# Edge phase: query table kept resident in SBUF, sharing the aggregate buffer at a two-bucket offset, in place of per-unit query loads

A Trainium2 kernel in raw Bass, reviewed for correctness before it was run.

## The reference

~~~python
import numpy as np
import jax
import jax.numpy as jnp
def _softmax(x, axis=-1):
    return jax.nn.softmax(x, axis=axis)
def _gelu(x):
    return jax.nn.gelu(x, approximate=True)
def _silu(x):
    return jax.nn.silu(x)
def _sigmoid(x):
    return jax.nn.sigmoid(x)
def _layernorm(x, axis=-1, eps=1e-05):
    m = jnp.mean(x, axis=axis, keepdims=True)
    v = jnp.var(x, axis=axis, keepdims=True)
    return (x - m) / jnp.sqrt(v + eps)
def _scatter_add(tgt, idx, src, axis=0):
    return tgt.at[idx].add(src)
def _segment_sum(src, seg, n):
    return jax.ops.segment_sum(src, seg, n)
kernel_name = 'mk_gnn_preln_d1_gnn_r8_3e21d9'
def setup_inputs(seed: int=0):
    np.random.seed(seed)
    _w = jnp.asarray
    def _rec_inputs():
        import jax
        import jax.numpy as jnp
        _gk = jax.random.key(seed)
        x = -8.776e-05 + 1 * jax.random.normal(jax.random.fold_in(_gk, 1), (12500, 256), jnp.float32)
        _s = jax.random.randint(jax.random.fold_in(_gk, 2), (100000,), 0, 12500, jnp.int32)
        _d = jax.random.randint(jax.random.fold_in(_gk, 3), (100000,), 0, 12500, jnp.int32)
        _loop = jnp.arange(12500, dtype=jnp.int32)
        src = jnp.concatenate([_s, _d, _loop])
        dst = jnp.concatenate([_d, _s, _loop])
        _o = jnp.argsort(dst, stable=True)
        src = src[_o]
        dst = dst[_o]
        edge_attr_64 = jax.random.uniform(jax.random.fold_in(_gk, 11), (212500, 64), jnp.float32, 0.0, 1)
        edge_weight = jax.random.uniform(jax.random.fold_in(_gk, 13), (212500,), jnp.float32, 0.0, 0.999995)
        return (x, src, dst, edge_attr_64, edge_weight)
    x, src, dst, edge_attr_64, edge_weight = _rec_inputs()
    def _L0_gnn_setup():
        import jax, jax.numpy as jnp
        import numpy as np
        N = 2500
        E = 30000
        H = 256
        NH = 8
        HD = H // NH
        NRBF = 64
        EPS = 1e-05
        key = jax.random.key(seed)
        ks = jax.random.split(key, 20)
        s = 0.05
        return {'x': jax.random.normal(ks[0], (N, H), jnp.float32), 'edge_index': jax.random.randint(ks[1], (2, E), 0, N, dtype=jnp.int64), 'rbf': jax.random.uniform(ks[2], (E, NRBF), jnp.float32), 'cutoff': jax.random.uniform(ks[3], (E,), jnp.float32), 'w1': jax.random.normal(ks[4], (NRBF, H), jnp.float32) * s, 'b1': jnp.zeros((H,), jnp.float32), 'w2': jax.random.normal(ks[5], (H, H), jnp.float32) * s, 'b2': jnp.zeros((H,), jnp.float32), 'ln_w': jnp.ones((H,), jnp.float32), 'ln_b': jnp.zeros((H,), jnp.float32), 'wq': jax.random.normal(ks[6], (H, H), jnp.float32) * s, 'bq': jnp.zeros((H,), jnp.float32), 'wk': jax.random.normal(ks[7], (H, H), jnp.float32) * s, 'bk': jnp.zeros((H,), jnp.float32), 'wv': jax.random.normal(ks[8], (H, H), jnp.float32) * s, 'bv': jnp.zeros((H,), jnp.float32), 'wo': jax.random.normal(ks[9], (H, H), jnp.float32) * s, 'bo': jnp.zeros((H,), jnp.float32), 'gate': jnp.array([0.1], jnp.float32)}
    _L0_gnn_all = _L0_gnn_setup()
    _L0_gnn_in = {k: v for k, v in _L0_gnn_all.items() if k in ('w1', 'b1', 'w2', 'b2', 'ln_w', 'ln_b', 'wq', 'bq', 'wk', 'bk', 'wv', 'bv', 'wo', 'bo', 'gate')}
    del _L0_gnn_all
    return {'x': x, 'src': src, 'dst': dst, 'edge_attr_64': edge_attr_64, 'edge_weight': edge_weight, 'L0_gnn_w1': _L0_gnn_in['w1'], 'L0_gnn_b1': _L0_gnn_in['b1'], 'L0_gnn_w2': _L0_gnn_in['w2'], 'L0_gnn_b2': _L0_gnn_in['b2'], 'L0_gnn_ln_w': _L0_gnn_in['ln_w'], 'L0_gnn_ln_b': _L0_gnn_in['ln_b'], 'L0_gnn_wq': _L0_gnn_in['wq'], 'L0_gnn_bq': _L0_gnn_in['bq'], 'L0_gnn_wk': _L0_gnn_in['wk'], 'L0_gnn_bk': _L0_gnn_in['bk'], 'L0_gnn_wv': _L0_gnn_in['wv'], 'L0_gnn_bv': _L0_gnn_in['bv'], 'L0_gnn_wo': _L0_gnn_in['wo'], 'L0_gnn_bo': _L0_gnn_in['bo'], 'L0_gnn_gate': _L0_gnn_in['gate']}
def reference(x, src, dst, edge_attr_64, edge_weight, L0_gnn_w1, L0_gnn_b1, L0_gnn_w2, L0_gnn_b2, L0_gnn_ln_w, L0_gnn_ln_b, L0_gnn_wq, L0_gnn_bq, L0_gnn_wk, L0_gnn_bk, L0_gnn_wv, L0_gnn_bv, L0_gnn_wo, L0_gnn_bo, L0_gnn_gate):
    import jax
    import jax.numpy as jnp
    def _L0_gnn_ref(x, edge_index, rbf, cutoff, w1, b1, w2, b2, ln_w, ln_b, wq, bq, wk, bk, wv, bv, wo, bo, gate):
        import jax, jax.numpy as jnp
        import numpy as np
        N = 2500
        E = 30000
        H = 256
        NH = 8
        HD = H // NH
        NRBF = 64
        EPS = 1e-05
        row, col = (edge_index[0], edge_index[1])
        n = x.shape[0]
        mu = jnp.mean(x, axis=-1, keepdims=True)
        var = jnp.mean((x - mu) ** 2, axis=-1, keepdims=True)
        xn = (x - mu) * jax.lax.rsqrt(var + EPS) * ln_w + ln_b
        w_phys = (jax.nn.silu(rbf @ w1 + b1) @ w2 + b2) * cutoff[:, None]
        msg_phys = xn[col] * w_phys
        Q = (xn @ wq + bq).reshape(n, NH, HD)
        K = (xn @ wk + bk).reshape(n, NH, HD)
        V = (xn @ wv + bv).reshape(n, NH, HD)
        q_e, k_e, v_e = (Q[row], K[col], V[col])
        scores = jnp.sum(q_e * k_e, axis=-1) / np.sqrt(HD)
        scores = scores * cutoff[:, None]
        attn = jax.nn.softmax(scores, axis=1)
        msg_attn = (attn[..., None] * v_e).reshape(-1, H)
        combined = msg_phys + gate * msg_attn
        aggr = jax.ops.segment_sum(combined, row, num_segments=n)
        return x + aggr @ wo + bo
    edge_index = jnp.stack([src, dst])
    h = jnp.maximum(_layernorm(x, axis=-1), 0.0)
    x = x + _L0_gnn_ref(h, edge_index, edge_attr_64, edge_weight, L0_gnn_w1, L0_gnn_b1, L0_gnn_w2, L0_gnn_b2, L0_gnn_ln_w, L0_gnn_ln_b, L0_gnn_wq, L0_gnn_bq, L0_gnn_wk, L0_gnn_bk, L0_gnn_wv, L0_gnn_bv, L0_gnn_wo, L0_gnn_bo, L0_gnn_gate)
    return x
_drawn_inputs = setup_inputs
def setup_inputs(seed=0):
    import zlib
    import numpy as np
    out = dict(_drawn_inputs(seed))
    spreads = {'L0_gnn_b1': (0.0, 0.1),
     'L0_gnn_b2': (0.0, 0.1),
     'L0_gnn_ln_w': (1.0, 0.2),
     'L0_gnn_ln_b': (0.0, 0.1),
     'L0_gnn_bq': (0.0, 2.0),
     'L0_gnn_bk': (0.0, 0.8),
     'L0_gnn_bv': (0.0, 0.742),
     'L0_gnn_bo': (0.0, 0.1)}
    factors = {'L0_gnn_wq': 6.642, 'L0_gnn_wk': 6.664}
    for name, (base, spread) in spreads.items():
        noise = np.random.default_rng([zlib.crc32(name.encode()), seed]).standard_normal(out[name].shape)
        drawn = base * np.exp(spread * noise) if base else spread * noise
        out[name] = jnp.asarray(drawn.astype(out[name].dtype))
    for name, factor in factors.items():
        out[name] = (out[name] * factor).astype(out[name].dtype)
    return out
~~~

## The kernel before

This version passed the check below.

Parts that the change does not touch are left out, as marked.

~~~python
from contextlib import ExitStack
import concourse.bass as bass
from concourse import mybir
F32 = mybir.dt.float32
BF16 = mybir.dt.bfloat16
I16 = mybir.dt.int16
I32 = mybir.dt.int32
ALU = mybir.AluOpType
ACT = mybir.ActivationFunctionType
AX_X = mybir.AxisListType.X
P = 128
N = 12500
E = 212500
H = 256
NH, HD = 8, 32
NRBF = 64
EPS = 1e-5
BUCKETS = -(-N // P)
NPAD = BUCKETS * P
LAST_ROWS = N - (BUCKETS - 1) * P
SHIFT = 7
COLS = E // P
TAIL = E - COLS * P
GC = 8
GROUPS = -(-(COLS + 1) // GC)
CPAD = GROUPS * GC
BODY = 16
BODIES = GROUPS // BODY
LASTG = GROUPS - 1
LASTC = COLS - LASTG * GC
RING = 4
NOBUCKET = 200
CHUNKS = ((0, 1), (1, 3), (3, 7), (7, 11), (11, 13))
TMAX = 512
IDS = BUCKETS + 2
VBUCKETS = 46
NB = 9
BATCHES = -(-BUCKETS // NB)
LASTB = BUCKETS - (BATCHES - 1) * NB
TILE_SLOTS = (3, 4, 6, 7, 9, 10, 12, 13, 14)
UNIT = 2 * P
USHIFT = 8
DEPTH = 8
UNITS = -(-((E + BUCKETS * (UNIT - 1)) // UNIT) // DEPTH) * DEPTH
SLOTS = UNITS * UNIT
FULL = E // UNIT
REC = H + 4
R_CUT, R_DST, R_LOC = H, H + 1, H + 2
TAB = 3 * H
ZROWS = 16
ZPIECES = UNIT // ZROWS
KVDEPTH = 4
MDEPTH = 4
LAG = 3
NG = 7
NGROUPS = BUCKETS // NG
def build(nc, x, src, dst, rbf, weight, w1, b1, w2, b2, ln_w, ln_b, wq, bq, wk, bk, wv, bv, wo, bo, gate, out):
    recs = nc.dram_tensor("records", [SLOTS, REC], F32).ap()
    table = nc.dram_tensor("kvx_table", [NPAD, TAB], F32).ap()
    queries = nc.dram_tensor("query_table", [NPAD, H], F32).ap()
    base = nc.dram_tensor("x_plus_h", [NPAD, H], F32).ap()
    with ExitStack() as ctx:
        def sb(name, shape, dt, stack=ctx):
            return stack.enter_context(nc.sbuf_tensor(name, shape, dt))
        def sem(name):
            return ctx.enter_context(nc.semaphore(name))
        ident = sb("ident", [P, P], F32)
        ones_bf = sb("ones_bf", [P, P], BF16)
        iota1 = sb("iota1", [P, P], F32)
        wos = sb("wos", [P, 2, H], F32)
        bparts = sb("bparts", [3, 4 * H], BF16)
        unit_bucket = sb("unit_bucket", [1, UNITS], I32)
        lagged_bucket = sb("lagged_bucket", [1, UNITS + DEPTH], I32)
        BQ, BKV, BO = slice(0, H), slice(H, 3 * H), slice(3 * H, 4 * H)
        prep(nc, sem, x, src, dst, rbf, weight, w1, b1, w2, b2, ln_w, ln_b, wq, bq, wk, bk, wv, bv, wo, bo,
             gate, recs, table, queries, base, ident, ones_bf, iota1, wos, bparts, unit_bucket, lagged_bucket, BQ, BKV)
        aggr = sb("aggr", [P, BUCKETS, H], F32)
        edges(nc, sem, recs, table, queries, ident, iota1, unit_bucket, lagged_bucket, aggr)
        finish(nc, sem, base, out, ident, ones_bf, wos, bparts, aggr, BO)
def prep(nc, sem, x, src, dst, rbf, weight, w1, b1, w2, b2, ln_w, ln_b, wq, bq, wk, bk, wv, bv, wo, bo,
         gate, recs, table, queries, base, ident, ones_bf, iota1, wos, bparts, unit_bucket, lagged_bucket, BQ, BKV):
    with ExitStack() as st:
        def sb(name, shape, dt=F32):
            return st.enter_context(nc.sbuf_tensor(name, shape, dt))
        def ps(name, shape, dt=F32):
            return st.enter_context(nc.psum_tensor(name, shape, dt))
# ... lines 87 to 162 left out
        NPAR = 16 * 17
        SEGMENTS = ((0, 1), (1, 2), (2, 3), (3, 7), (7, 9), (9, 10), (10, 11), (11, 12), (12, 13))
# ... lines 165 to 175 left out
        def _(sp):
# ... lines 177 to 192 left out
            sp.dma_start(recs[FULL * UNIT:, :].rearrange("(u n s) f -> u n (s f)", n=ZPIECES, s=ZROWS),
                         zero[0:UNITS - FULL, :].unsqueeze(1).to_broadcast([UNITS - FULL, ZPIECES, ZROWS * REC])).then_inc(s["zeros_stored"], 16)
            def load(g, q, turned):
                if turned is not None:
# ... lines 197 to 212 left out
        def _(pool):
# ... lines 214 to 216 left out
            pool.memset(rbf_in[:, RING - 1, :], 0.0).then_inc(s["filled"], 1)
            pool.iota(ids[:, :], [[1, IDS]], base=0, channel_multiplier=0, allow_small_or_imprecise_dtypes=True).then_inc(s["consts"], 1)
            pool.memset(zero, 0.0).then_inc(s["consts"], 1)
            pool.memset(ident[:, :], 0.0).then_inc(s["consts"], 1)
# ... lines 221 to 223 left out
            pool.memset(mhalf[:, :], -0.5).then_inc(s["consts"], 1)
            pool.iota(iota1[:, :], [[1, P]], base=1, channel_multiplier=0, allow_small_or_imprecise_dtypes=True).then_inc(s["consts"], 1)
            pool.iota(piece[:, :], [[1, ZPIECES]], base=0, channel_multiplier=0, allow_small_or_imprecise_dtypes=True).then_inc(s["consts"], 1)
            pool.iota(unit_no, [[1, UNITS]], base=0, channel_multiplier=0, allow_small_or_imprecise_dtypes=True).then_inc(s["consts"], 1)
            pool.wait_ge(s["consts"], 10)
            pool.affine_select(out=ident[:, :], in_=ident[:, :], compare_op=ALU.not_equal, fill=1.0, base=0,
# ... lines 230 to 268 left out
        def _(dve):
            steps = [0]
            def link(ins):
                steps[0] += 1
                ins.then_inc(s["v"], 1)
# ... lines 274 to 277 left out
            dve.tensor_copy(bucket[:], bucket_i).then_inc(s["bucket_ready"], 1)
            dve.tensor_scalar(cut[:, 0:BUCKETS], ids[:, 0:BUCKETS], -1.0, 0.5, ALU.mult, ALU.add).then_inc(s["bucket_ready"], 1)
            dve.memset(cut[:, BUCKETS:], 0.5 - BUCKETS).then_inc(s["bucket_ready"], 1)
            dve.memset(run[:], 0.0).then_inc(s["bucket_ready"], 1)
            dve.wait_ge(s["bucket_ready"], 4)
            def tally(b, q):
                dve.tensor_scalar(equal[:, q * CPAD:(q + 1) * CPAD], bucket[:], ids[:, bass.ds(b, 1)], 0.0, ALU.is_equal, ALU.add,
                                  accum_out=count[:, bass.ds(b, 1)]).then_inc(s["tallied"], 1)
            tally(0, 0)
            tally(1, 1)
# ... lines 288 to 291 left out
            dve.wait_ge(s["params_loaded"], NPAR)
            link(dve.tensor_copy(bias_p[:, 0, :], bias_f))
            link(dve.tensor_tensor(bias_r, bias_f, bias_p[:, 0, :], ALU.subtract))
            link(dve.tensor_copy(bias_p[:, 1, :], bias_r))
            link(dve.tensor_tensor(bias_p[:, 2, :], bias_r, bias_p[:, 1, :], ALU.subtract))
            link(dve.tensor_scalar(bias_f, bias_p[:, 0, :], ident[0:3, 0:1], None, ALU.mult))
            link(dve.scalar_tensor_tensor(bias_r, bias_p[:, 1, :], ident[0:3, 1:2], bias_f, ALU.mult, ALU.add))
            dve.scalar_tensor_tensor(bparts[:], bias_p[:, 2, :], ident[0:3, 2:3], bias_r, ALU.mult, ALU.add).then_inc(s["bias_done"], 1)
            dve.wait_ge(s["counted"], BUCKETS + 1 - VBUCKETS)
            link(dve.tensor_tensor(count[:, VBUCKETS:], above[:, VBUCKETS:BUCKETS], above[:, VBUCKETS + 1:], ALU.subtract))
            dve.tensor_scalar(count[:, VBUCKETS:], count[:, VBUCKETS:], 0.5, None, ALU.mult).then_inc(s["tallied"], 1)
            dve.wait_ge(s["totals"], 1)
            link(dve.tensor_scalar(units_i[:], kv_ps[:, 0:BUCKETS], float(UNIT - 1), None, ALU.add))
            link(dve.tensor_scalar(units_i[:], units_i[:], USHIFT, None, ALU.logical_shift_right))
            link(dve.tensor_copy(units_f[:], units_i[:]))
            dve.tensor_tensor_scan(end_f[:], units_f[:], zero98[:], 0.0, ALU.add, ALU.add).then_inc(s["unit_ready"], 1)
            dve.wait_ge(s["unit_ready"], 1)
            link(dve.tensor_tensor(units_f[:], end_f[:], units_f[:], ALU.subtract))
            link(dve.scalar_tensor_tensor(run[:, 0:BUCKETS], units_f[:], float(UNIT), tq_ps[:, 0:BUCKETS], ALU.mult, ALU.add))
            dve.wait_ge(s["ends_turned"], 1)
            link(dve.tensor_copy(end_col[:], cs_ps[0:BUCKETS, 0:1]))
            link(dve.tensor_scalar(last_unit[:], end_col[:], float(ZPIECES), -float(ZPIECES), ALU.mult, ALU.add))
            link(dve.tensor_scalar(last_unit[:], last_unit[:], 0.0, None, ALU.max))
            dve.tensor_scalar(last_piece[:], piece[0:BUCKETS, :], last_unit[:, 0:1], None, ALU.add).then_inc(s["ends_ready"], 1)
            link(dve.tensor_scalar(src_i, src_i, P - 1, None, ALU.bitwise_and))
            dve.tensor_scalar(meta[:, :, 2], src_i, 1.0, 1.0, ALU.mult, ALU.add).then_inc(s["meta_ready"], 1)
            dve.tensor_scalar(unit_no, unit_no, end_col[:, 0:1], None, ALU.is_ge).then_inc(s["unit_ready"], 1)
            def compare(b, m, chunk, nth):
# ... lines 320 to 322 left out
                c0, T = lo * BODY * GC, (hi - lo) * BODY * GC
                dve.tensor_scalar(eq[:, m, 0:T], bucket[:, c0:c0 + T], ids[:, bass.ds(b, 1)], None, ALU.is_equal).then_inc(s["compared"], 1)
            def count_up(b, m, chunk, nth):
                lo, hi = CHUNKS[chunk]
                T = (hi - lo) * BODY * GC
                dve.wait_ge(s["compared"], nth + 1)
                if not (isinstance(nth, int) and nth == 0):
                    dve.wait_ge(s["settled"], nth)
                dve.tensor_tensor_scan(cs_ps[:, 0:T], eq[:, m, 0:T], eq[:, m, 0:T], run[:, bass.ds(b, 1)], ALU.add, ALU.max).then_inc(s["scanned"], 1)
            def settle(b, m, chunk, nth):
                lo, hi = CHUNKS[chunk]
# ... lines 334 to 336 left out
                dve.copy_predicated(pos[:, c0:c0 + T], eq[:, m, 0:T].bitcast(I16), cs_ps[:, 0:T])
                dve.tensor_copy(run[:, bass.ds(b, 1)], cs_ps[:, T - 1:T]).then_inc(s["settled"], 1)
            def first_chunk(j):
                for m in range(7):
# ... lines 341 to 344 left out
            first_chunk(0)
            with dve.Fori(1, BUCKETS // 7) as j:
                first_chunk(j)
            HU = UNITS // 2
            dve.wait_ge(s["units_found"], 1)
            for k, of in enumerate((kv_ps, tq_ps)):
                dve.tensor_scalar(unit_bucket[:, k * HU:(k + 1) * HU], of[0:1, 0:HU], float(BUCKETS - 1), None, ALU.min)
                dve.tensor_scalar(lagged_bucket[:, LAG + k * HU:LAG + (k + 1) * HU], of[0:1, 0:HU], float(BUCKETS - 1), None, ALU.min)
            dve.memset(lagged_bucket[:, 0:LAG], 0)
            dve.memset(lagged_bucket[:, LAG + UNITS:], 0).then_inc(s["unit_ready"], 1)
            dve.wait_ge(s["params_loaded"], NPAR)
            def statistics(of, i, lo, h, a, b):
                n = tiles_of(lo)
                for t in range(a, b):
                    dve.bn_stats(stats[:, t, :], of[:, t, :]).then_inc(s["stats_done"], 1)
                if b < n:
                    return
                before = i * (2 * NB) + h * n
                dve.wait_ge(s["stats_done"], before + n)
# ... lines 364 to 366 left out
                dve.wait_ge(s["aggregated"], before + n)
                dve.tensor_scalar(ve[:, h, 0:n], mv[:, h, 0:n, 1], EPS, None, ALU.add).then_inc(s["ve_done"], 1)
            def normaliser(i, lo, h):
                n = tiles_of(lo)
# ... lines 371 to 375 left out
                dve.wait_ge(s["small"], c + 2)
                dve.tensor_scalar(r2[:, h, 0:n], r2[:, h, 0:n], -0.5, 1.5, ALU.mult, ALU.add).then_inc(s["small"], 1)
                dve.wait_ge(s["small"], c + 3)
                dve.tensor_tensor(rs[:, h, 0:n], r0[:, h, 0:n], r2[:, h, 0:n], ALU.mult).then_inc(s["small"], 1)
                dve.wait_ge(s["small"], c + 4)
                dve.scalar_tensor_tensor(nb[:, h, 0:n], mv[:, h, 0:n, 0], -1.0, rs[:, h, 0:n], ALU.mult, ALU.mult).then_inc(s["small"], 1)
            def prepare(i, lo, k):
                n = tiles_of(lo)
                if k == 0:
                    dve.wait_ge(s["x_loaded"], i * 16 + 16 if lo < BATCHES - 1 else i * 16 + 32)
                    statistics(xg, i, lo, 0, 0, 5)
                if k == 1:
# ... lines 388 to 395 left out
                if k == 10:
                    dve.tensor_tensor(xg[:, 0:n], xg[:, 0:n], hg[:, 0:n], ALU.add).then_inc(s["base_done"], 1)
                if k == 14:
                    normaliser(i, lo, 1)
            def finish_xn(i, lo, k):
                n = tiles_of(lo - 1)
                if k == 0:
                    dve.wait_ge(s["z_done"], i * NB if lo < BATCHES else BUCKETS)
                    dve.tensor_tensor(hg[:, 0:n], hg[:, 0:n], lnw_b[:].unsqueeze(1).to_broadcast([P, n, H]), ALU.mult).then_inc(s["lnw_done"], 1)
                if k == 2:
                    dve.wait_ge(s["lnw_done"], i)
                    if lo > 1:
                        dve.wait_ge(s["table_stored"], i * 16 - 16)
                    dve.tensor_tensor(kvx[:, 0:n, 2 * H:3 * H], hg[:, 0:n], lnb_b[:].unsqueeze(1).to_broadcast([P, n, H]), ALU.add).then_inc(s["xn_done"], 1)
            def body(i, lo):
                chunk = next((c + 1 for c, (a, b) in enumerate(CHUNKS) if a <= lo < b), None)
# ... lines 412 to 415 left out
                for k in range(BODY):
# ... lines 417 to 422 left out
                    for j in range(4):
# ... lines 424 to 426 left out
                        dve.wait_ge(s["w_done"], g * 4 + j + 1)
                        dve.tensor_tensor(rows[:, q, 2 * j:2 * j + 2, 0:H], w_ps[j % 2][:], b2b[:].unsqueeze(1).to_broadcast([P, 2, H]), ALU.add).then_inc(s["w_out"], 1)
                        if 1 <= j <= len(mine):
                            settle(own + mine[j - 1], j - 1, chunk, done + mine[j - 1])
# ... lines 431 to 440 left out
        def _(pe):
            pe.wait_ge(s["tallied"], VBUCKETS + 1)
            pe.wait_ge(s["consts"], 12)
            pe.matmul(kv_ps[:, 0:BUCKETS], ones_f[:], count[:], start=True, stop=True)
            pe.matmul(tq_ps[:, 0:BUCKETS], tri_f[:], count[:], start=True, stop=True).then_inc(s["totals"], 1)
            pe.wait_ge(s["unit_ready"], 1)
            pe.transpose(cs_ps[0:BUCKETS, 0:P], end_f[:], ident[:]).then_inc(s["ends_turned"], 1)
            HU = UNITS // 2
# ... lines 449 to 453 left out
            def turn(g, k, i, final):
                pe.wait_ge(rbf_loaded[k % RING], 16 * (GROUPS // RING + 1) if final else (i * (BODY // RING) + k // RING) * 16 + 16)
                if not (isinstance(g, int) and g == 0):
                    pe.wait_ge(s["rT_out"], g)
# ... lines 458 to 530 left out
        def _(act):
# ... lines 532 to 543 left out
            def tally(b, q, n):
                if n is not None:
                    act.wait_ge(s["counted"], n)
                act.activation(tallied[:, q * CPAD:(q + 1) * CPAD], bucket[:], ACT.Sign, bias=cut[:, bass.ds(b, 1)],
                               accum_out=above[:, bass.ds(b, 1)]).then_inc(s["counted"], 1)
            for n in range(3):
                tally(VBUCKETS + n, n % 2, n - 1 if n >= 2 else None)
# ... lines 551 to 557 left out
            def evacuate(g, k):
                act.wait_ge(s["rbf_turned"], g + 1)
                if not (isinstance(g, int) and g < 2):
                    act.wait_ge(s["hid_done"], g * 2 - 2)
                act.activation(rT[:, k % 2, :], rT_ps[:], ACT.Copy).then_inc(s["rT_out"], 1)
            def silu(g, k, c):
                act.wait_ge(s["hid_done"], g * 2 + c + 1)
# ... lines 565 to 569 left out
            def place(g, k, i, lo):
# ... lines 571 to 573 left out
                act.activation(rows[:, q, :, H:REC], meta[:, bass.ds(g * GC, GC), :], ACT.Copy)
                act.activation(slot_i[:, q, :], pos[:, bass.ds(g * GC, GC)], ACT.Copy, bias=-1.0).then_inc(s["placed"], 1)
            def prepare(i, lo, k):
                n = tiles_of(lo)
# ... lines 578 to 596 left out
            def tables(i, lo, t):
# ... lines 598 to 601 left out
                act.activation(kvx[:, t, 0:H], kv_ps[:, 0:H], ACT.Copy)
                act.activation(kvx[:, t, H:2 * H], kv_ps[:, H:2 * H], ACT.Copy, scale=gate_b[:, 0:1]).then_inc(s["kv_out"], 1)
                act.wait_ge(s["q_done"], c + 1)
                act.activation(qf[:, t, :], tq_ps[:, H:2 * H], ACT.Copy).then_inc(s["q_out"], 1)
            def store(i, lo):
                n = tiles_of(lo - 1)
# ... lines 608 to 611 left out
                act.wait_ge(s["q_out"], c)
                act.dma_start(queries[to, :].rearrange("(t p) f -> p t f", p=P), qf[:, 0:n, :]).then_inc(s["q_stored"], 16)
            evacuate(0, 0)
            silu(0, 0, 0)
# ... lines 616 to 618 left out
            def body(i, lo):
# ... lines 620 to 623 left out
                for k in range(BODY):
# ... lines 625 to 634 left out
                    if t is not None:
                        act.wait_ge(s["xnt_ps"], (i - 1) * NB + t + 1)
                        act.activation(xnT[:].rearrange("p k e -> p (k e)"), tq_ps[:, 0:H], ACT.Copy).then_inc(s["xnt_sb"], 1)
                        tables(i, lo, t)
                    if lo < BATCHES:
# ... lines 640 to 645 left out
            act.wait_ge(s["q_stored"], 16 * BATCHES)
def edges(nc, sem, recs, table, queries, ident, iota1, unit_bucket, lagged_bucket, aggr):
    with ExitStack() as st:
        def sb(name, shape, dt=F32):
            return st.enter_context(nc.sbuf_tensor(name, shape, dt))
        def ps(name, shape, dt=F32):
            return st.enter_context(nc.psum_tensor(name, shape, dt))
        rec = sb("urec", [P, DEPTH, 2, REC])
        dst_i = sb("udst", [P, DEPTH, 2], I32)
        qt = sb("uq", [P, DEPTH, H])
        kvx = sb("ukvx", [P, KVDEPTH, 2, TAB])
        oh = sb("uonehot", [P, DEPTH, 2, P])
        ohc = sb("uonehot_cut", [P, DEPTH, 2, P])
        ohT = sb("uonehotT", [P, 2, 2, P])
        prod = sb("uprod", [P, 2, 2 * NH, HD])
        sc = sb("uscores", [P, 2, 2, NH])
        mx = sb("umax", [P, 2, 2])
        ex = sb("uexp", [P, 2, 2, NH])
        sm = sb("usum", [P, 2, 2])
# ... lines 665 to 667 left out
        turn_ps = [ps(f"turn_ps{k}", [P, 4, P]) for k in range(2)]
        q_ps = [ps(f"uq_ps{k}", [P, 2, H]) for k in range(2)]
        attn_ps = [ps(f"attn_ps{k}", [P, 512]) for k in range(2)]
        ag_ps = [ps(f"ag_ps{k}", [P, 512]) for k in range(2)]
        s = {n: sem("u_" + n) for n in (
            "zeroed", "dst_ready", "dst_waited", "select_waited", "onehot_ready", "cut_ready", "turned", "ohT_ready", "qe_done",
            "qk_done", "phys_done", "scored", "weighted", "max_done", "exp_ready", "recip_done", "attn_ready",
            "av_done", "ag_done", "ag_added")}
        rec_in = [sem(f"u_rec_in{k}") for k in range(DEPTH)]
        q_in = [sem(f"u_q_in{k}") for k in range(DEPTH)]
        kvx_in = [sem(f"u_kvx_in{k}") for k in range(KVDEPTH)]
        TURNS = UNITS // DEPTH
        GATHER_AHEAD, SELECT_AHEAD, TURN_AHEAD = 3, 4, 2
        ZSPLIT = 2 * BUCKETS // 5
        rec_v = recs.rearrange("(u p j) f -> u p j f", p=P, j=2)
        q_v = queries.rearrange("(b p) f -> b p f", p=P)
        def turns(eng, body):
            for k in range(DEPTH):
                body(k, k, 0, True, False)
            with eng.Fori(1, TURNS - 1) as i:
                for k in range(DEPTH):
                    body(i * DEPTH + k, k, i, False, False)
            for k in range(DEPTH):
                body((TURNS - 1) * DEPTH + k, k, TURNS - 1, False, True)
        def ahead(fn, n, u, k, i, first, last):
            if not (last and k + n >= DEPTH):
                fn(u + n, (k + n) % DEPTH, i + (k + n) // DEPTH, first and k + n < DEPTH)
        def behind(fn, n, u, k, i, first):
            if not (first and k < n):
                fn(u - n, (k - n) % DEPTH, i - (k < n), first)
        block = st.enter_context(nc.Block())
        @block.sync
        def _(sp):
            bucket_of = [None] * DEPTH
            def unit(u, k, i, first, last):
                if k == 0:
                    _, bucket_of[:] = nc.values_load_multi_w_load_instructions(
                        unit_bucket[0:1, bass.ds(u, DEPTH)], engines=[mybir.EngineType.SP], min_val=0, max_val=BUCKETS - 1)
                if not first:
                    sp.wait_ge(s["phys_done"], u - (DEPTH - 1))
                    sp.wait_ge(s["weighted"], u - (DEPTH - 1))
                    sp.wait_ge(s["cut_ready"], u - (DEPTH - 1))
                sp.dma_start(rec[:, k], rec_v[u] if isinstance(u, int) else rec_v[bass.ds(u, 1)].rearrange("a p j f -> p (a j) f")).then_inc(rec_in[k], 16)
                if not first:
                    sp.wait_ge(s["qe_done"], u - (DEPTH - 1))
                sp.dma_start(qt[:, k], q_v[bass.ds(bucket_of[k], 1)].rearrange("a p f -> p (a f)")).then_inc(q_in[k], 16)
            turns(sp, unit)
        @block.gpsimd
        def _(pool):
            def gather(u, k, i, first):
                if not (first and k < KVDEPTH):
                    pool.wait_ge(s["av_done"], u - (KVDEPTH - 1))
                    pool.wait_ge(s["phys_done"], u - (KVDEPTH - 1))
                pool.wait_ge(s["dst_ready"], u + 1)
                pool.sem_inc(s["dst_waited"], 1)
                for j in range(2):
                    pool.indirect_dma_start(kvx[:, k % KVDEPTH, j, :], None, table,
                                            bass.IndirectOffsetOnAxis(ap=dst_i[:, k, j:j + 1], axis=0)).then_inc(kvx_in[k % KVDEPTH], 16)
            def select(u, k, i, first):
                pool.wait_ge(rec_in[k], i * 16 + 16)
                if not first:
                    pool.wait_ge(s["ag_done"], u - (DEPTH - 1))
                pool.sem_inc(s["select_waited"], 1)
                for j in range(2):
                    m = pool.tensor_scalar(oh[:, k, j, :], iota1[:], rec[:, k, j, R_LOC:R_LOC + 1], None, ALU.is_equal)
                m.then_inc(s["onehot_ready"], 1)
            for k in range(GATHER_AHEAD):
                gather(k, k, 0, True)
            for k in range(SELECT_AHEAD):
                select(k, k, 0, True)
            pool.memset(aggr[:, 0:ZSPLIT, :], 0.0).then_inc(s["zeroed"], 1)
            def unit(u, k, i, first, last):
                ahead(gather, GATHER_AHEAD, u, k, i, first, last)
                ahead(select, SELECT_AHEAD, u, k, i, first, last)
            turns(pool, unit)
        @block.scalar
        def _(act):
            def destinations(u, k, i, first):
                act.wait_ge(rec_in[k], i * 16 + 16)
                act.activation(dst_i[:, k, :], rec[:, k, :, R_DST], ACT.Copy).then_inc(s["dst_ready"], 1)
            def evacuate(u, k, i, first):
                act.wait_ge(s["turned"], u + 1)
                if not (first and k < 2):
                    act.wait_ge(s["qe_done"], u - 1)
                act.activation(ohT[:, k % 2], turn_ps[k % 2][:, 0:2, :], ACT.Copy).then_inc(s["ohT_ready"], 1)
            def cut_off(u, k, i, first):
                act.wait_ge(s["onehot_ready"], u + 1)
                for j in range(2):
                    m = act.activation(ohc[:, k, j, :], oh[:, k, j, :], ACT.Copy, scale=rec[:, k, j, R_CUT:R_CUT + 1])
                m.then_inc(s["cut_ready"], 1)
            def exponent(u, k, i, first):
                q = k % 2
                act.wait_ge(s["max_done"], u + 1)
                if not (first and k < 2):
                    act.wait_ge(s["attn_ready"], u - 1)
                for j in range(2):
                    m = act.activation(ex[:, q, j, :], sc[:, q, j, :], ACT.Exp, bias=mx[:, q, j:j + 1], accum_out=sm[:, q, j:j + 1])
                m.then_inc(s["exp_ready"], 1)
            def keep(u, k, b):
                act.wait_ge(s["ag_done"], u + 1)
                act.activation(aggr[:, bass.ds(b, 1), :].rearrange("p a f -> p (a f)"), ag_ps[k % 2][:, 0:H], ACT.Copy).then_inc(s["ag_added"], 1)
            for k in range(SELECT_AHEAD):
                destinations(k, k, 0, True)
            bucket_of = [None] * DEPTH
            for k in range(TURN_AHEAD):
                evacuate(k, k, 0, True)
                cut_off(k, k, 0, True)
            def unit(u, k, i, first, last):
                if k == 0:
                    _, bucket_of[:] = nc.values_load_multi_w_load_instructions(
                        lagged_bucket[0:1, 0:DEPTH] if first else lagged_bucket[0:1, bass.ds(u, DEPTH)],
                        engines=[mybir.EngineType.Activation], min_val=0, max_val=BUCKETS - 1)
                ahead(evacuate, TURN_AHEAD, u, k, i, first, last)
                ahead(cut_off, TURN_AHEAD, u, k, i, first, last)
# ... lines 782 to 785 left out
            turns(act, unit)
            _, rest = nc.values_load_multi_w_load_instructions(lagged_bucket[0:1, UNITS:UNITS + DEPTH], engines=[mybir.EngineType.Activation], min_val=0, max_val=BUCKETS - 1)
            for n in range(LAG):
                keep(UNITS - LAG + n, DEPTH - LAG + n, rest[n])
        @block.tensor
        def _(pe):
            def turn(u, k, i, first):
                pe.wait_ge(s["onehot_ready"], u + 1)
                if not (first and k < 2):
                    pe.wait_ge(s["ohT_ready"], u - 1)
                for j in range(2):
                    m = pe.transpose(turn_ps[k % 2][:, j, :], oh[:, k, j, :], ident[:])
                m.then_inc(s["turned"], 1)
            def query(u, k, i, first):
                pe.wait_ge(s["ohT_ready"], u + 1)
                pe.wait_ge(q_in[k], i * 16 + 16)
                if not (first and k < 2):
                    pe.wait_ge(s["qk_done"], u - 1)
                for j in range(2):
                    m = pe.matmul(q_ps[k % 2][:, j, :], ohT[:, k % 2, j, :], qt[:, k, :], start=(j == 0), stop=True, skip_group_check=True)
                m.then_inc(s["qe_done"], 1)
            def aggregate(u, k, b, begin):
                pe.wait_ge(s["cut_ready"], u + 1)
                pe.wait_ge(s["phys_done"], u + 1)
                if not (begin and k < 2):
                    pe.wait_ge(s["ag_added"], u - 1)
                for j in range(2):
                    pe.matmul(ag_ps[k % 2][:, 0:H], ohc[:, k, j, :], phys[:, k % MDEPTH, j, :], start=(j == 0), stop=False)
                pe.wait_ge(s["av_done"], u + 1)
                for j in range(2):
                    pe.matmul(ag_ps[k % 2][:, 0:H], oh[:, k, j, :], av[:, k % MDEPTH, j, :], start=False, stop=False)
                if begin and k == 0:
                    pe.wait_ge(s["zeroed"], 2)
                else:
                    pe.wait_ge(s["ag_added"], u)
                pe.matmul(ag_ps[k % 2][:, 0:H], ident[:], aggr[:, bass.ds(b, 1), :].rearrange("p a f -> p (a f)"), start=False, stop=True).then_inc(s["ag_done"], 1)
            for k in range(TURN_AHEAD):
                turn(k, k, 0, True)
            query(0, 0, 0, True)
            bucket_of = [None] * DEPTH
            def unit(u, k, i, first, last):
                if k == 0:
                    _, bucket_of[:] = nc.values_load_multi_w_load_instructions(
                        lagged_bucket[0:1, 0:DEPTH] if first else lagged_bucket[0:1, bass.ds(u, DEPTH)],
                        engines=[mybir.EngineType.PE], min_val=0, max_val=BUCKETS - 1)
                ahead(turn, TURN_AHEAD, u, k, i, first, last)
                ahead(query, 1, u, k, i, first, last)
                if not (first and k < LAG):
                    aggregate(u - LAG, (k - LAG) % DEPTH, bucket_of[k], first)
            turns(pe, unit)
            _, rest = nc.values_load_multi_w_load_instructions(lagged_bucket[0:1, UNITS:UNITS + DEPTH], engines=[mybir.EngineType.PE], min_val=0, max_val=BUCKETS - 1)
            for n in range(LAG):
                aggregate(UNITS - LAG + n, DEPTH - LAG + n, rest[n], False)
        @block.vector
        def _(dve):
            dve.memset(aggr[:, ZSPLIT:, :], 0.0).then_inc(s["zeroed"], 1)
            def query_key(u, k, i, first):
                q = k % 2
                dve.wait_ge(s["qe_done"], u + 1)
                dve.wait_ge(kvx_in[k % KVDEPTH], i * (32 * DEPTH // KVDEPTH) + 32 * (k // KVDEPTH + 1))
                if not (first and k < 2):
                    dve.wait_ge(s["scored"], u - 1)
                dve.tensor_tensor(prod[:, q].rearrange("p (j h) d -> p j (h d)", j=2), q_ps[q][:], kvx[:, k % KVDEPTH, :, 0:H], ALU.mult).then_inc(s["qk_done"], 1)
            def physical(u, k, i, first):
                if not (first and k < MDEPTH):
                    dve.wait_ge(s["ag_done"], u - (MDEPTH - 1))
                dve.tensor_tensor(phys[:, k % MDEPTH], rec[:, k, :, 0:H], kvx[:, k % KVDEPTH, :, 2 * H:3 * H], ALU.mult).then_inc(s["phys_done"], 1)
            def score(u, k, i, first):
                q = k % 2
                dve.wait_ge(s["qk_done"], u + 1)
                if not (first and k < 2):
                    dve.wait_ge(s["exp_ready"], u - 1)
                dve.tensor_reduce(sc[:, q].rearrange("p j h -> p (j h)"), prod[:, q], AX_X, ALU.add).then_inc(s["scored"], 1)
            def weigh(u, k, i, first):
                q = k % 2
                dve.wait_ge(s["scored"], u + 1)
                dve.scalar_tensor_tensor(sc[:, q], sc[:, q], float(HD) ** -0.5, rec[:, k, :, R_CUT:R_CUT + 1].to_broadcast([P, 2, NH]), ALU.mult, ALU.mult).then_inc(s["weighted"], 1)
            def maximum(u, k, i, first):
                q = k % 2
                dve.wait_ge(s["weighted"], u + 1)
                dve.tensor_reduce(mx[:, q], sc[:, q], AX_X, ALU.max, negate=True).then_inc(s["max_done"], 1)
            def invert(u, k, i, first):
                q = k % 2
# ... lines 869 to 877 left out
            def attend(u, k, i, first):
# ... lines 879 to 882 left out
                dve.tensor_tensor(av[:, k % MDEPTH].rearrange("p j (h d) -> p j h d", h=NH),
                                  kvx[:, k % KVDEPTH, :, H:2 * H].rearrange("p j (h d) -> p j h d", h=NH),
                                  attn_ps[q][:, 0:2 * NH].rearrange("p (j h) -> p j h", j=2).unsqueeze(3).to_broadcast([P, 2, NH, HD]), ALU.mult).then_inc(s["av_done"], 1)
            def unit(u, k, i, first, last):
                query_key(u, k, i, first)
                physical(u, k, i, first)
# ... lines 889 to 895 left out
            U = UNITS
# ... lines 897 to 900 left out
def finish(nc, sem, base, out, ident, ones_bf, wos, bparts, aggr, BO):
    with ExitStack() as st:
        def sb(name, shape, dt=F32):
            return st.enter_context(nc.sbuf_tensor(name, shape, dt))
        def ps(name, shape, dt=F32):
            return st.enter_context(nc.psum_tensor(name, shape, dt))
# ... lines 907 to 917 left out
        PAIRS = NGROUPS // 2
# ... lines 919 to 928 left out
        def _(sp):
            def store(g, q):
                sp.wait_ge(s["summed"], g * NG + NG)
                to = out_v[g] if isinstance(g, int) else out_v[bass.ds(g, 1)].rearrange("a p t f -> p (a t) f")
                sp.dma_start(to, ot[:, q]).then_inc(stored[q], 16)
            def group(g, q, i, first, last):
                if not first:
                    store(g - 2, q)
# ... lines 937 to 947 left out
        def _(act):
            def group(g, q, i, first, last):
                for t in range(NG):
                    b = (q * NG + t) % 2
                    act.wait_ge(s["turned"], g * NG + t + 1)
                    if not (first and q * NG + t < 2):
                        act.wait_ge(s["projected"], g * NG + t - 1)
                    act.activation(agT[:, b], t_ps[b][:, 0:2, :], ACT.Copy).then_inc(s["turned_out"], 1)
            pairs(act, group)
        @block.tensor
        def _(pe):
            def transposed(g, q, t, first):
# ... lines 960 to 966 left out
                m.then_inc(s["turned"], 1)
            def group(g, q, i, first, last):
                if first and q == 0:
                    transposed(0, 0, 0, True)
# ... lines 971 to 985 left out
        def _(dve):
            def copy(g, q, first):
# ... lines 988 to 990 left out
                dve.tensor_copy(ag[:, q], of).then_inc(s["copied"], 1)
            def group(g, q, i, first, last):
                if first and q == 0:
                    copy(0, 0, True)
# ... lines 995 to 999 left out
                for t in range(NG):
                    b = (q * NG + t) % 2
                    dve.wait_ge(s["projected"], g * NG + t + 1)
                    dve.tensor_tensor(ot[:, q, t, :], o_ps[b][:, 0:H], bs[:, q, t, :], ALU.add).then_inc(s["summed"], 1)
            pairs(dve, group)
_INS = ["x", "src", "dst", "edge_attr_64", "edge_weight", "L0_gnn_w1", "L0_gnn_b1", "L0_gnn_w2", "L0_gnn_b2", "L0_gnn_ln_w",
        "L0_gnn_ln_b", "L0_gnn_wq", "L0_gnn_bq", "L0_gnn_wk", "L0_gnn_bk", "L0_gnn_wv", "L0_gnn_bv", "L0_gnn_wo", "L0_gnn_bo",
        "L0_gnn_gate"]
def kernel(**inputs):
# ... lines 1009 to 1014 left out
    for name in _INS:
        a = _np.ascontiguousarray(inputs[name])
        arrays[f"in_{name}"] = a
        args.append(nc.dram_tensor(f"in_{name}", a.shape, _mybir.dt.from_np(a.dtype), kind="ExternalInput").ap())
    args.append(nc.dram_tensor("out", (N, H), F32, kind="ExternalOutput").ap())
# ... lines 1020 to 1023 left out
~~~

## The change

The edge phase used to fetch a 128x256 query block from DRAM for every 256-edge unit. The change loads all 98 query blocks once into the aggregate buffer, shifted by `QLAG = 2` buckets. Units arrive in bucket order, so a query slot is dead before an aggregate needs it. ScalarE clears the next bucket's slot from a zero row just ahead of use, and the up-front memset of the whole buffer goes away. Forcing at least one unit per bucket keeps the chain of clears unbroken.

~~~diff
--- before.py
+++ after.py
@@ -51,8 +51,9 @@
 ZPIECES = UNIT // ZROWS
 KVDEPTH = 4
 MDEPTH = 4
 LAG = 3
+QLAG = 2
 NG = 7
 NGROUPS = BUCKETS // NG
 def build(nc, x, src, dst, rbf, weight, w1, b1, w2, b2, ln_w, ln_b, wq, bq, wk, bk, wv, bv, wo, bo, gate, out):
     recs = nc.dram_tensor("records", [SLOTS, REC], F32).ap()
@@ -68,14 +69,14 @@
         ones_bf = sb("ones_bf", [P, P], BF16)
         iota1 = sb("iota1", [P, P], F32)
         wos = sb("wos", [P, 2, H], F32)
         bparts = sb("bparts", [3, 4 * H], BF16)
-        unit_bucket = sb("unit_bucket", [1, UNITS], I32)
+        unit_bucket = sb("unit_bucket", [1, UNITS + DEPTH], I32)
         lagged_bucket = sb("lagged_bucket", [1, UNITS + DEPTH], I32)
         BQ, BKV, BO = slice(0, H), slice(H, 3 * H), slice(3 * H, 4 * H)
         prep(nc, sem, x, src, dst, rbf, weight, w1, b1, w2, b2, ln_w, ln_b, wq, bq, wk, bk, wv, bv, wo, bo,
              gate, recs, table, queries, base, ident, ones_bf, iota1, wos, bparts, unit_bucket, lagged_bucket, BQ, BKV)
-        aggr = sb("aggr", [P, BUCKETS, H], F32)
+        aggr = sb("aggr", [P, BUCKETS + QLAG, H], F32)
         edges(nc, sem, recs, table, queries, ident, iota1, unit_bucket, lagged_bucket, aggr)
         finish(nc, sem, base, out, ident, ones_bf, wos, bparts, aggr, BO)
 def prep(nc, sem, x, src, dst, rbf, weight, w1, b1, w2, b2, ln_w, ln_b, wq, bq, wk, bk, wv, bv, wo, bo,
          gate, recs, table, queries, base, ident, ones_bf, iota1, wos, bparts, unit_bucket, lagged_bucket, BQ, BKV):
@@ -300,9 +301,9 @@
             dve.wait_ge(s["counted"], BUCKETS + 1 - VBUCKETS)
             link(dve.tensor_tensor(count[:, VBUCKETS:], above[:, VBUCKETS:BUCKETS], above[:, VBUCKETS + 1:], ALU.subtract))
             dve.tensor_scalar(count[:, VBUCKETS:], count[:, VBUCKETS:], 0.5, None, ALU.mult).then_inc(s["tallied"], 1)
             dve.wait_ge(s["totals"], 1)
-            link(dve.tensor_scalar(units_i[:], kv_ps[:, 0:BUCKETS], float(UNIT - 1), None, ALU.add))
+            link(dve.tensor_scalar(units_i[:], kv_ps[:, 0:BUCKETS], 1.0, float(UNIT - 1), ALU.max, ALU.add))
             link(dve.tensor_scalar(units_i[:], units_i[:], USHIFT, None, ALU.logical_shift_right))
             link(dve.tensor_copy(units_f[:], units_i[:]))
             dve.tensor_tensor_scan(end_f[:], units_f[:], zero98[:], 0.0, ALU.add, ALU.add).then_inc(s["unit_ready"], 1)
             dve.wait_ge(s["unit_ready"], 1)
@@ -350,8 +351,9 @@
             for k, of in enumerate((kv_ps, tq_ps)):
                 dve.tensor_scalar(unit_bucket[:, k * HU:(k + 1) * HU], of[0:1, 0:HU], float(BUCKETS - 1), None, ALU.min)
                 dve.tensor_scalar(lagged_bucket[:, LAG + k * HU:LAG + (k + 1) * HU], of[0:1, 0:HU], float(BUCKETS - 1), None, ALU.min)
             dve.memset(lagged_bucket[:, 0:LAG], 0)
+            dve.memset(unit_bucket[:, UNITS:], 0)
             dve.memset(lagged_bucket[:, LAG + UNITS:], 0).then_inc(s["unit_ready"], 1)
             dve.wait_ge(s["params_loaded"], NPAR)
             def statistics(of, i, lo, h, a, b):
                 n = tiles_of(lo)
@@ -651,9 +653,9 @@
         def ps(name, shape, dt=F32):
             return st.enter_context(nc.psum_tensor(name, shape, dt))
         rec = sb("urec", [P, DEPTH, 2, REC])
         dst_i = sb("udst", [P, DEPTH, 2], I32)
-        qt = sb("uq", [P, DEPTH, H])
+        zrow = sb("uzero", [P, H])
         kvx = sb("ukvx", [P, KVDEPTH, 2, TAB])
         oh = sb("uonehot", [P, DEPTH, 2, P])
         ohc = sb("uonehot_cut", [P, DEPTH, 2, P])
         ohT = sb("uonehotT", [P, 2, 2, P])
@@ -673,15 +675,14 @@
             "zeroed", "dst_ready", "dst_waited", "select_waited", "onehot_ready", "cut_ready", "turned", "ohT_ready", "qe_done",
             "qk_done", "phys_done", "scored", "weighted", "max_done", "exp_ready", "recip_done", "attn_ready",
             "av_done", "ag_done", "ag_added")}
         rec_in = [sem(f"u_rec_in{k}") for k in range(DEPTH)]
-        q_in = [sem(f"u_q_in{k}") for k in range(DEPTH)]
+        q_in = [sem(f"u_q_in{k}") for k in range(2)]
         kvx_in = [sem(f"u_kvx_in{k}") for k in range(KVDEPTH)]
         TURNS = UNITS // DEPTH
         GATHER_AHEAD, SELECT_AHEAD, TURN_AHEAD = 3, 4, 2
-        ZSPLIT = 2 * BUCKETS // 5
         rec_v = recs.rearrange("(u p j) f -> u p j f", p=P, j=2)
-        q_v = queries.rearrange("(b p) f -> b p f", p=P)
+        q_v = queries.rearrange("(b p) f -> p b f", p=P)
         def turns(eng, body):
             for k in range(DEPTH):
                 body(k, k, 0, True, False)
             with eng.Fori(1, TURNS - 1) as i:
@@ -697,21 +698,17 @@
                 fn(u - n, (k - n) % DEPTH, i - (k < n), first)
         block = st.enter_context(nc.Block())
         @block.sync
         def _(sp):
-            bucket_of = [None] * DEPTH
+            sp.dma_start(aggr[:, QLAG:QLAG + DEPTH, :], q_v[:, 0:DEPTH, :]).then_inc(q_in[0], 16)
             def unit(u, k, i, first, last):
-                if k == 0:
-                    _, bucket_of[:] = nc.values_load_multi_w_load_instructions(
-                        unit_bucket[0:1, bass.ds(u, DEPTH)], engines=[mybir.EngineType.SP], min_val=0, max_val=BUCKETS - 1)
                 if not first:
                     sp.wait_ge(s["phys_done"], u - (DEPTH - 1))
                     sp.wait_ge(s["weighted"], u - (DEPTH - 1))
                     sp.wait_ge(s["cut_ready"], u - (DEPTH - 1))
                 sp.dma_start(rec[:, k], rec_v[u] if isinstance(u, int) else rec_v[bass.ds(u, 1)].rearrange("a p j f -> p (a j) f")).then_inc(rec_in[k], 16)
-                if not first:
-                    sp.wait_ge(s["qe_done"], u - (DEPTH - 1))
-                sp.dma_start(qt[:, k], q_v[bass.ds(bucket_of[k], 1)].rearrange("a p f -> p (a f)")).then_inc(q_in[k], 16)
+                if first and k == DEPTH - 1:
+                    sp.dma_start(aggr[:, QLAG + DEPTH:QLAG + BUCKETS, :], q_v[:, DEPTH:BUCKETS, :]).then_inc(q_in[1], 16)
             turns(sp, unit)
         @block.gpsimd
         def _(pool):
             def gather(u, k, i, first):
@@ -734,9 +731,8 @@
             for k in range(GATHER_AHEAD):
                 gather(k, k, 0, True)
             for k in range(SELECT_AHEAD):
                 select(k, k, 0, True)
-            pool.memset(aggr[:, 0:ZSPLIT, :], 0.0).then_inc(s["zeroed"], 1)
             def unit(u, k, i, first, last):
                 ahead(gather, GATHER_AHEAD, u, k, i, first, last)
                 ahead(select, SELECT_AHEAD, u, k, i, first, last)
             turns(pool, unit)
@@ -763,8 +759,11 @@
                 for j in range(2):
                     m = act.activation(ex[:, q, j, :], sc[:, q, j, :], ACT.Exp, bias=mx[:, q, j:j + 1], accum_out=sm[:, q, j:j + 1])
                 m.then_inc(s["exp_ready"], 1)
             def keep(u, k, b):
+                if isinstance(u, int) and u == 0:
+                    act.wait_ge(s["zeroed"], 1)
+                act.activation(aggr[:, bass.ds(b + 1, 1), :].rearrange("p a f -> p (a f)"), zrow[:], ACT.Copy)
                 act.wait_ge(s["ag_done"], u + 1)
                 act.activation(aggr[:, bass.ds(b, 1), :].rearrange("p a f -> p (a f)"), ag_ps[k % 2][:, 0:H], ACT.Copy).then_inc(s["ag_added"], 1)
             for k in range(SELECT_AHEAD):
                 destinations(k, k, 0, True)
@@ -795,15 +794,16 @@
                     pe.wait_ge(s["ohT_ready"], u - 1)
                 for j in range(2):
                     m = pe.transpose(turn_ps[k % 2][:, j, :], oh[:, k, j, :], ident[:])
                 m.then_inc(s["turned"], 1)
-            def query(u, k, i, first):
+            def query(u, k, b, first):
                 pe.wait_ge(s["ohT_ready"], u + 1)
-                pe.wait_ge(q_in[k], i * 16 + 16)
+                if k == 0:
+                    pe.wait_ge(q_in[0 if first else 1], 16)
                 if not (first and k < 2):
                     pe.wait_ge(s["qk_done"], u - 1)
                 for j in range(2):
-                    m = pe.matmul(q_ps[k % 2][:, j, :], ohT[:, k % 2, j, :], qt[:, k, :], start=(j == 0), stop=True, skip_group_check=True)
+                    m = pe.matmul(q_ps[k % 2][:, j, :], ohT[:, k % 2, j, :], aggr[:, bass.ds(b + QLAG, 1), :].rearrange("p a f -> p (a f)"), start=(j == 0), stop=True, skip_group_check=True)
                 m.then_inc(s["qe_done"], 1)
             def aggregate(u, k, b, begin):
                 pe.wait_ge(s["cut_ready"], u + 1)
                 pe.wait_ge(s["phys_done"], u + 1)
@@ -814,32 +814,39 @@
                 pe.wait_ge(s["av_done"], u + 1)
                 for j in range(2):
                     pe.matmul(ag_ps[k % 2][:, 0:H], oh[:, k, j, :], av[:, k % MDEPTH, j, :], start=False, stop=False)
                 if begin and k == 0:
-                    pe.wait_ge(s["zeroed"], 2)
+                    pe.wait_ge(s["zeroed"], 1)
                 else:
                     pe.wait_ge(s["ag_added"], u)
                 pe.matmul(ag_ps[k % 2][:, 0:H], ident[:], aggr[:, bass.ds(b, 1), :].rearrange("p a f -> p (a f)"), start=False, stop=True).then_inc(s["ag_done"], 1)
             for k in range(TURN_AHEAD):
                 turn(k, k, 0, True)
             query(0, 0, 0, True)
+            asker = [None] * DEPTH
             bucket_of = [None] * DEPTH
             def unit(u, k, i, first, last):
+                if k == 0:
+                    _, asker[:] = nc.values_load_multi_w_load_instructions(
+                        unit_bucket[0:1, 1:1 + DEPTH] if first else unit_bucket[0:1, bass.ds(u + 1, DEPTH)],
+                        engines=[mybir.EngineType.PE], min_val=0, max_val=BUCKETS - 1)
                 if k == 0:
                     _, bucket_of[:] = nc.values_load_multi_w_load_instructions(
                         lagged_bucket[0:1, 0:DEPTH] if first else lagged_bucket[0:1, bass.ds(u, DEPTH)],
                         engines=[mybir.EngineType.PE], min_val=0, max_val=BUCKETS - 1)
                 ahead(turn, TURN_AHEAD, u, k, i, first, last)
-                ahead(query, 1, u, k, i, first, last)
+                if not (last and k + 1 >= DEPTH):
+                    query(u + 1, (k + 1) % DEPTH, asker[k], first and k + 1 < DEPTH)
                 if not (first and k < LAG):
                     aggregate(u - LAG, (k - LAG) % DEPTH, bucket_of[k], first)
             turns(pe, unit)
             _, rest = nc.values_load_multi_w_load_instructions(lagged_bucket[0:1, UNITS:UNITS + DEPTH], engines=[mybir.EngineType.PE], min_val=0, max_val=BUCKETS - 1)
             for n in range(LAG):
                 aggregate(UNITS - LAG + n, DEPTH - LAG + n, rest[n], False)
         @block.vector
         def _(dve):
-            dve.memset(aggr[:, ZSPLIT:, :], 0.0).then_inc(s["zeroed"], 1)
+            dve.memset(zrow[:], 0.0)
+            dve.memset(aggr[:, 0:QLAG, :], 0.0).then_inc(s["zeroed"], 1)
             def query_key(u, k, i, first):
                 q = k % 2
                 dve.wait_ge(s["qe_done"], u + 1)
                 dve.wait_ge(kvx_in[k % KVDEPTH], i * (32 * DEPTH // KVDEPTH) + 32 * (k // KVDEPTH + 1))
~~~

## The check

The check is the build for the chip, then a run in the instruction-level simulator with its race detector on. The run must end, and the outputs must be finite and agree with the reference within bounds. The ways it can end:

A. it passes
B. a data race: two accesses to the same memory (SBUF, PSUM or DRAM) that nothing orders, a PSUM bank conflict among them
C. a semaphore race: a wait that different increments can meet, or an increment or clear that is not ordered with a wait and can change what the wait sees
D. deadlock or hang: instructions wait on each other for ever, whether the build finds the cycle, the simulator stops, or the run times out
E. NaN or inf turns up in an output or on the way
F. wrong values: finite, but they differ from the reference by more than the check allows
G. a read of memory that was never written or still holds another tile's data, or an access out of bounds
H. the build refuses the kernel: no space, an operand or instruction that the hardware rules do not allow, or a check of the builder such as low-precision accumulation
I. the chip stops the program with an error

## The review, before the run

**Layout.** The query of bucket b is in slot b+2 and its aggregate in slot b. `keep(u)` writes zero to slot b+1, which held query b-1, and then writes the sum to slot b. The highest slot is 97+2 = 99 of 100, and the highest clear is slot 98. The 49 or so padding units are clamped to bucket 97, so they clear slot 98 repeatedly and leave query 97 in slot 99 alone. Safe.

**Skipped buckets.** `1.0, float(UNIT - 1), ALU.max, ALU.add` gives every bucket a unit. The self loops already ensure this, so `UNITS = 928` still suffices.

**Query loads.** `q_in[0]` covers slots 2..9. The first eight units reach bucket 7 at most, which is slot 9. `query(8)` has k == 0 and `first` False, so it waits on `q_in[1]`. Each semaphore receives one 16 and is waited at 16. Safe.

**Clear against query reads (ACT after PE).** In ACT unit U, `evacuate(U+2)` waits for `qe_done >= U+1` before `keep(U-3)`. Every query of an older bucket has finished. The DMA writes are ordered through the same chain. Safe.

**Sum and clear against the aggregate matmul.** PE waits `ag_added >= u` before it reads slot b. `ag_added` comes from the second activation of `keep`, after the clear in program order. The sum write waits for `ag_done`. Safe.

**Initial zeros.** VectorE writes `zrow` and slots 0..1, then increments `zeroed` once. ACT waits in `keep(0)`, and PE waits for 1. Safe.

**Register loads.** `unit_bucket[ds(u+1, 8)]` ends at column 928, inside 936, and the tail is memset. PE now holds eight more values, a small build risk. `aggr` grows by 2 KiB per partition and `zrow` adds 1 KiB, while `qt` gives back 8 KiB. The hidden part of `finish` must index `aggr` by slices, because 100 columns do not divide by `NG`.

**Removed SP wait on `qe_done`.** It protected only `qt`. The `rec` reuse still has its three waits.

**Clear against clear (ACT after ACT).** This place deserves the least trust. The line
`act.activation(aggr[:, bass.ds(b + 1, 1), :]..., zrow[:], ACT.Copy)`
has no increment and stands before `act.wait_ge(s["ag_done"], u + 1)`. A bucket has about 2176 edges, hence about nine units. `keep(u)` and `keep(u+1)` therefore usually write the same slot b+1.

An ordering would need ACT, before the second clear, to wait on something that follows the first. The first increment after the first clear is `ag_added = u+1`. Its consumer is `aggregate(u+1)`, seen by ACT only as `ag_done >= u+2`, which is waited after the second clear.

With U = u+3, among the visible earlier waits in unit U+1 are these:
- `turned >= U+4` follows `aggregate(u)` on PE, which needs only `ag_added >= u`.
- `qe_done >= U+2` depends on `ohT_ready >= U+2`, produced before the first clear.
- `onehot_ready >= U+4` depends on a much older `ag_done`.
- `max_done` follows `physical(U+1)` if `maximum` is not lagged. That needs `ag_done >= u+1`, one unit short.

So two writes of the same bytes are ordered by ACT program order alone. The Trainium skill's "VectorE: DVE Perf Modes" warns that the pipeline flush does not replace a semaphore for same-engine read-after-write. For write-after-write the evidence is this kernel. ACT's `tally` alternates between two halves of the scratch `tallied` and waits on its own `counted`, which protects nothing but an overwritten scratch output. The old `keep` had its only write after `ag_done`, so its repeats were ordered.

Both writes store zero, so values would be right. Only the race detector would object. The doubt is whether it counts same-engine writes, and whether the hidden VectorE order supplies the missing edge.

**Numerics.** The products and sums are unchanged, and the added seed is an exact zero.

Chances: A 0.27, B 0.60, C 0.02, D 0.02, E 0.01, F 0.02, G 0.02, H 0.03, I 0.01.

Forecast: B

## The result

The version failed with a data race.

~~~text
RaceCondition: Single-core race (core 0)
WRITE(aggr) without proper synchronization with prior op WRITE(aggr) which is Activation instruction #2177, but this WRITE is only synchronized with Activation instructions through #2176.
Prior Instruction I-20355 : ACT Activation out=[dt.float32@aggr_set:R[Activation_tmp_20353][[25600, 128], [1, 256]]] in=[dt.float32@uzero_set:[[256, 128], [1, 256]], 0, 1, 0] func=ActivationFunctionType.Copy 
Current Instruction I-20384 : ACT Activation out=[dt.float32@aggr_set:R[Activation_tmp_20382][[25600, 128], [1, 256]]] in=[dt.float32@uzero_set:[[256, 128], [1, 256]], 0, 1, 0] func=ActivationFunctionType.Copy 
~~~

## The repair

A later version passed the same check. Against the failing version:

~~~diff
--- before.py
+++ after.py
@@ -756,18 +756,20 @@
                 act.wait_ge(s["max_done"], u + 1)
                 if not (first and k < 2):
                     act.wait_ge(s["attn_ready"], u - 1)
                 for j in range(2):
                     m = act.activation(ex[:, q, j, :], sc[:, q, j, :], ACT.Exp, bias=mx[:, q, j:j + 1], accum_out=sm[:, q, j:j + 1])
                 m.then_inc(s["exp_ready"], 1)
             def keep(u, k, b):
                 if isinstance(u, int) and u == 0:
                     act.wait_ge(s["zeroed"], 1)
+                else:
+                    act.wait_ge(s["ag_added"], u)
                 act.activation(aggr[:, bass.ds(b + 1, 1), :].rearrange("p a f -> p (a f)"), zrow[:], ACT.Copy)
                 act.wait_ge(s["ag_done"], u + 1)
                 act.activation(aggr[:, bass.ds(b, 1), :].rearrange("p a f -> p (a f)"), ag_ps[k % 2][:, 0:H], ACT.Copy).then_inc(s["ag_added"], 1)
             for k in range(SELECT_AHEAD):
                 destinations(k, k, 0, True)
             bucket_of = [None] * DEPTH
             for k in range(TURN_AHEAD):
                 evacuate(k, k, 0, True)
                 cut_off(k, k, 0, True)
~~~

## Why

**The fault.** In `keep(u)` two lines stand in this order:

`act.activation(aggr[:, bass.ds(b + 1, 1), :].rearrange("p a f -> p (a f)"), zrow[:], ACT.Copy)`
`act.wait_ge(s["ag_done"], u + 1)`

The clear carries no increment and is issued before the only wait in `keep` that runs on every trip. About 2176 edges per bucket make about nine units of 256, so `keep(u)` and `keep(u+1)` usually have the same `b` and clear the same slot.

**Why nothing orders the two clears.** The first increment in `keep` after the clear is `ag_added`, raised to u+1 by the second activation of `keep(u)`. PE waits for that value in `aggregate(u+1)` (`pe.wait_ge(s["ag_added"], u)`, there with u+1) and then raises `ag_done` to u+2. ACT waits for u+2 inside `keep(u+1)`, one line after the second clear.

Of `ag_done`, ACT has by then seen u+1, from `keep(u)`. That value needs only `ag_added >= u`, which covers `keep(u-1)` and stops short of the clear in `keep(u)`.

**The message.** Both instructions named are ACT copies with `uzero_set` as input and a register-addressed `aggr` slot as output, so both are this clear line. The earlier one is Activation instruction #2177. The later one is "only synchronized with Activation instructions through #2176". The known prefix ends one instruction before the first clear, so no increment at or after that clear had reached ACT. The checker therefore does not take ACT program order as ordering two ACT writes.

The version before had one `aggr` write in `keep`, placed after the `ag_done` wait. Consecutive writes were ordered through PE, and it passed.

**The repair.** It adds two lines:

`else:`
`act.wait_ge(s["ag_added"], u)`

After `keep(0)` to `keep(u-1)`, `ag_added` stands at u. The wait thus says that the sum write of `keep(u-1)` has completed. That write follows the clear of `keep(u-1)` in the ACT stream, and the checker counts completions as a prefix of the stream, so the earlier clear is covered too.

Inside `Fori`, u is not an `int`, so the `else` branch is taken. In the unrolled first and last turns and in the tail u is an `int`, non-zero for every trip but `keep(0)`, with the same result. Only `keep(0)` skips the wait, and it has no earlier clear. The increments waited for come from ACT instructions already issued, and they need nothing from the waiting `keep`, so no deadlock is added.

This is a real ordering and not a way of hiding the pair, although both writes store zero. Moving the clear below the `ag_done` wait should order the pair as well, by the chain the old sum write used (not run).

**What has nothing to do with it.** The repair leaves all else as it was, and the result passes. The offset `QLAG`, the two query loads and their `q_in` waits, the forced minimum of one unit per bucket, the longer `unit_bucket`, the shared `zeroed` count and the PE register loads are all cleared by that.

**Not settled.** The message does not say which units the two clears belong to, nor which instruction #2176 is. Part of ACT's unit body and part of VectorE's are left out. The report shows only that they gave no ordering for the pair that was caught.

## On a chip

Probably only the checker objects: by the code both writes put the same zeros into the slot, and PE reads that slot for accumulation only after `ag_added` has passed both. The Trainium skill describes ScalarE's queue as strict FIFO and reports stale same-engine reads after writes, but gives no measurement of two ScalarE instructions writing the same SBUF bytes. The failing version was not run on a chip.

## The review in hindsight

The review was right, down to the line and the pair of instructions. The deciding step was to ask what ACT must have waited on before the second clear, and to find that "The first increment after the first clear is `ag_added = u+1`", seen by ACT only as `ag_done >= u+2`, "which is waited after the second clear". It then tried four other waits on ACT (`turned`, `qe_done`, `onehot_ready`, `max_done`) and found each short of the clear, `max_done` on the condition that `maximum` is not lagged; it did not go through `attn_ready`. The repair's wait on `ag_added` supplies exactly the missing edge.

It left 0.27 on a pass, doubting whether the checker counts same-engine writes. Its own evidence spoke to that: ScalarE's `tally` waits on its own `counted` before it overwrites a half of `tallied`, and the old `keep` wrote `aggr` only behind `ag_done`. The other open point, the VectorE lines left out above, could not be closed by reading.

## What to carry to other kernels

When a write is added to a loop body, check it against its own earlier trips on the same engine: in this check, program order on one engine did not order two overlapping writes, even of equal values. Find the first increment attached to an engine instruction at or after the earlier write, and confirm that the engine waits for it, directly or through another engine, before the later write. A write placed ahead of the wait that guards its neighbour is not ordered by that trip's wait.
